# Value path split into two image halves, with reordered projections, a later value-sum step and extra clock-keeping matmuls on the Tensor engine

A Trainium2 kernel in raw Bass, reviewed for correctness before it was run.

## The reference

~~~python
import numpy as np
import jax
import jax.numpy as jnp
def _softmax(x, axis=-1):
    return jax.nn.softmax(x, axis=axis)
def _gelu(x):
    return jax.nn.gelu(x, approximate=True)
def _silu(x):
    return jax.nn.silu(x)
def _sigmoid(x):
    return jax.nn.sigmoid(x)
def _layernorm(x, axis=-1, eps=1e-05):
    m = jnp.mean(x, axis=axis, keepdims=True)
    v = jnp.var(x, axis=axis, keepdims=True)
    return (x - m) / jnp.sqrt(v + eps)
def _scatter_add(tgt, idx, src, axis=0):
    return tgt.at[idx].add(src)
def _segment_sum(src, seg, n):
    return jax.ops.segment_sum(src, seg, n)
kernel_name = 'mk_vit_tower_cls_d1_tok_img768_r4_b87bd7'
def setup_inputs(seed: int=0):
    np.random.seed(seed)
    _w = jnp.asarray
    def _rec_inputs():
        import jax
        import jax.numpy as jnp
        _rk = jax.random.key(seed)
        x = -0.000348323 + 0.999952 * jax.random.normal(jax.random.fold_in(_rk, 1), (16, 3, 96, 96), jnp.float32)
        cls_tok = 0.02 * jax.random.normal(jax.random.fold_in(_rk, 5), (1, 1, 192), jnp.float32)
        return (x, cls_tok)
    x, cls_tok = _rec_inputs()
    def _L0_tok_setup():
        import jax, jax.numpy as jnp
        import numpy as np
        PATCH = 16
        SHIFT = 1
        EPS = 1e-05
        def _shift_image(x, dy, dx):
            B, C, H, W = x.shape
            padded = jnp.pad(x, ((0, 0), (0, 0), (max(0, dy), max(0, -dy)), (max(0, dx), max(0, -dx))))
            return padded[:, :, max(0, -dy):max(0, -dy) + H, max(0, -dx):max(0, -dx) + W]
        key = jax.random.key(seed)
        k1, k2, k3 = jax.random.split(key, 3)
        B, C, H, Wd = (32, 3, 96, 96)
        dim = 192
        in_dim = 15 * PATCH * PATCH
        x = jax.random.normal(k1, (B, C, H, Wd), dtype=jnp.float32)
        W = jax.random.normal(k2, (in_dim, dim), dtype=jnp.float32) * (1.0 / np.sqrt(in_dim))
        b = jax.random.normal(k3, (dim,), dtype=jnp.float32) * 0.02
        gamma = jnp.ones((dim,), dtype=jnp.float32)
        beta = jnp.zeros((dim,), dtype=jnp.float32)
        return {'x': x, 'W': W, 'b': b, 'gamma': gamma, 'beta': beta}
    _L0_tok_all = _L0_tok_setup()
    _L0_tok_in = {k: v for k, v in _L0_tok_all.items() if k in ('W', 'b', 'gamma', 'beta')}
    del _L0_tok_all
    def _L0_attn_setup():
        import jax, jax.numpy as jnp
        import numpy as np
        B, N, C, H = (8, 256, 192, 12)
        D = C // H
        SCALE = D ** (-0.5)
        key = jax.random.key(seed)
        ks = jax.random.split(key, 5)
        s = lambda k, sh, fan: jax.random.normal(k, sh, jnp.float32) * fan ** (-0.5)
        return {'x': jax.random.normal(ks[0], (B, N, C), jnp.float32), 'w_qkv': s(ks[1], (C, 3 * C), C), 'b_qkv': jnp.zeros((3 * C,), jnp.float32), 'w_l': s(ks[2], (H, H), H), 'b_l': jnp.zeros((H,), jnp.float32), 'w_w': s(ks[3], (H, H), H), 'b_w': jnp.zeros((H,), jnp.float32), 'w_proj': s(ks[4], (C, C), C), 'b_proj': jnp.zeros((C,), jnp.float32)}
    _L0_attn_all = _L0_attn_setup()
    _L0_attn_in = {k: v for k, v in _L0_attn_all.items() if k in ('w_qkv', 'b_qkv', 'w_l', 'b_l', 'w_w', 'b_w', 'w_proj', 'b_proj')}
    del _L0_attn_all
    def _L0_ffn_setup():
        import jax, jax.numpy as jnp
        import numpy as np
        DECAY = 0.9
        EPS = 0.01
        TOP_K = 2
        key = jax.random.key(seed)
        k1, k2, k3, k4 = jax.random.split(key, 4)
        B, S, H, I, E = (4, 512, 192, 512, 8)
        return {'hidden_states': jax.random.normal(k1, (B, S, H), jnp.float32), 'router_w': jax.random.normal(k2, (E, H), jnp.float32) * 0.02, 'w1': jax.random.normal(k3, (E, I, H), jnp.float32) * 0.02, 'w2': jax.random.normal(k4, (E, H, I), jnp.float32) * 0.02}
    _L0_ffn_all = _L0_ffn_setup()
    _L0_ffn_in = {k: v for k, v in _L0_ffn_all.items() if k in ('router_w', 'w1', 'w2')}
    del _L0_ffn_all
    return {'x': x, 'cls_tok': cls_tok, 'L0_tok_W': _L0_tok_in['W'], 'L0_tok_b': _L0_tok_in['b'], 'L0_tok_gamma': _L0_tok_in['gamma'], 'L0_tok_beta': _L0_tok_in['beta'], 'L0_attn_w_qkv': _L0_attn_in['w_qkv'], 'L0_attn_b_qkv': _L0_attn_in['b_qkv'], 'L0_attn_w_l': _L0_attn_in['w_l'], 'L0_attn_b_l': _L0_attn_in['b_l'], 'L0_attn_w_w': _L0_attn_in['w_w'], 'L0_attn_b_w': _L0_attn_in['b_w'], 'L0_attn_w_proj': _L0_attn_in['w_proj'], 'L0_attn_b_proj': _L0_attn_in['b_proj'], 'L0_ffn_router_w': _L0_ffn_in['router_w'], 'L0_ffn_w1': _L0_ffn_in['w1'], 'L0_ffn_w2': _L0_ffn_in['w2']}
def reference(x, cls_tok, L0_tok_W, L0_tok_b, L0_tok_gamma, L0_tok_beta, L0_attn_w_qkv, L0_attn_b_qkv, L0_attn_w_l, L0_attn_b_l, L0_attn_w_w, L0_attn_b_w, L0_attn_w_proj, L0_attn_b_proj, L0_ffn_router_w, L0_ffn_w1, L0_ffn_w2):
    import jax
    import jax.numpy as jnp
    def _L0_tok_ref(x, W, b, gamma, beta):
        import jax, jax.numpy as jnp
        import numpy as np
        PATCH = 16
        SHIFT = 1
        EPS = 1e-05
        def _shift_image(x, dy, dx):
            B, C, H, W = x.shape
            padded = jnp.pad(x, ((0, 0), (0, 0), (max(0, dy), max(0, -dy)), (max(0, dx), max(0, -dx))))
            return padded[:, :, max(0, -dy):max(0, -dy) + H, max(0, -dx):max(0, -dx) + W]
        s = SHIFT
        x_cat = jnp.concatenate([x, _shift_image(x, -s, -s), _shift_image(x, -s, +s), _shift_image(x, +s, -s), _shift_image(x, +s, +s)], axis=1)
        B, C, H, Wd = x_cat.shape
        P = PATCH
        nh, nw = (H // P, Wd // P)
        patches = x_cat.reshape(B, C, nh, P, nw, P)
        patches = patches.transpose(0, 2, 4, 1, 3, 5)
        patches = patches.reshape(B, nh * nw, C * P * P)
        out = jnp.einsum('bnd,de->bne', patches, W) + b
        mu = jnp.mean(out, axis=-1, keepdims=True)
        var = jnp.mean(jnp.square(out - mu), axis=-1, keepdims=True)
        out = (out - mu) * jax.lax.rsqrt(var + EPS) * gamma + beta
        return out
    def _L0_attn_ref(x, w_qkv, b_qkv, w_l, b_l, w_w, b_w, w_proj, b_proj):
        import jax, jax.numpy as jnp
        import numpy as np
        B, N, C, H = (8, 256, 192, 12)
        D = C // H
        SCALE = D ** (-0.5)
        Bq, Nq, Cq = x.shape
        qkv = (x @ w_qkv + b_qkv).reshape(Bq, Nq, 3, H, D).transpose(2, 0, 3, 1, 4)
        q, k, v = (qkv[0] * SCALE, qkv[1], qkv[2])
        attn = jnp.einsum('bhnd,bhmd->bhnm', q, k)
        attn = jnp.einsum('bhnm,hg->bgnm', attn, w_l) + b_l[None, :, None, None]
        attn = jax.nn.softmax(attn, axis=-1)
        attn = jnp.einsum('bhnm,hg->bgnm', attn, w_w) + b_w[None, :, None, None]
        out = jnp.einsum('bhnm,bhmd->bnhd', attn, v).reshape(Bq, Nq, Cq)
        return out @ w_proj + b_proj
    def _L0_ffn_ref(hidden_states, router_w, w1, w2):
        import jax, jax.numpy as jnp
        import numpy as np
        DECAY = 0.9
        EPS = 0.01
        TOP_K = 2
        B, S, H = hidden_states.shape
        E = router_w.shape[0]
        flat = hidden_states.reshape(B * S, H)
        logits = flat @ router_w.T
        probs = jax.nn.softmax(logits, axis=-1)
        topk_probs, topk_idx = jax.lax.top_k(probs, TOP_K)
        importance = jax.lax.stop_gradient(probs).sum(axis=0)
        running = jnp.ones((E,), dtype=flat.dtype)
        blended = running + (1.0 - DECAY) * (importance - running)
        running = blended + EPS
        balance = running[topk_idx]
        balanced = topk_probs / balance
        balanced = balanced / balanced.sum(axis=-1, keepdims=True)
        h = jnp.einsum('th,eih->tei', flat, w1)
        h = jax.nn.silu(h)
        outs = jnp.einsum('tei,ehi->teh', h, w2)
        sel = jnp.take_along_axis(outs, topk_idx[:, :, None], axis=1)
        combined = (sel * balanced[..., None]).sum(axis=1)
        return combined.reshape(B, S, H)
    h = _L0_tok_ref(x, L0_tok_W, L0_tok_b, L0_tok_gamma, L0_tok_beta)
    h = jnp.concatenate([jnp.broadcast_to(cls_tok, (h.shape[0], 1, h.shape[2])), h], axis=1)
    h = h + _L0_attn_ref(_layernorm(h, axis=-1), L0_attn_w_qkv, L0_attn_b_qkv, L0_attn_w_l, L0_attn_b_l, L0_attn_w_w, L0_attn_b_w, L0_attn_w_proj, L0_attn_b_proj)
    h = h + _L0_ffn_ref(_layernorm(h, axis=-1), L0_ffn_router_w, L0_ffn_w1, L0_ffn_w2)
    return h
_drawn_inputs = setup_inputs
def setup_inputs(seed=0):
    import zlib
    import numpy as np
    out = dict(_drawn_inputs(seed))
    spreads = {'L0_tok_gamma': (1.0, 0.2),
     'L0_tok_beta': (0.0, 0.1),
     'L0_attn_b_qkv': (0.0, 0.1),
     'L0_attn_b_l': (0.0, 0.1),
     'L0_attn_b_w': (0.0, 0.1),
     'L0_attn_b_proj': (0.0, 0.1)}
    factors = {}
    for name, (base, spread) in spreads.items():
        noise = np.random.default_rng([zlib.crc32(name.encode()), seed]).standard_normal(out[name].shape)
        drawn = base * np.exp(spread * noise) if base else spread * noise
        out[name] = jnp.asarray(drawn.astype(out[name].dtype))
    for name, factor in factors.items():
        out[name] = (out[name] * factor).astype(out[name].dtype)
    return out
~~~

## The kernel before

This version passed the check below.

Parts that the change does not touch are left out, as marked.

~~~python
from contextlib import ExitStack
import concourse.bass as bass
from concourse import mybir
F32 = mybir.dt.float32
U32 = mybir.dt.uint32
I32 = mybir.dt.int32
ALU = mybir.AluOpType
ACT = mybir.ActivationFunctionType
AX = mybir.AxisListType
P = 128
IMAGES = 16
SIDE = 96
PATCH = 16
GRID = SIDE // PATCH
TOK = GRID * GRID + 1
T = IMAGES * TOK
TILES = -(-T // P)
TP = TILES * P
TAIL = T - (TILES - 1) * P
C = 192
HC = C // 2
HEADS = 12
DH = C // HEADS
SCALE = DH ** -0.5
EXPERTS = 8
INNER = 512
IC = INNER // P
TOPK = 2
FIRST, LAST = 0, EXPERTS - 1
ROUTED = range(1, EXPERTS - 1)
SLOTS = (TOPK * T - len(ROUTED)) // P + len(ROUTED)
GL = 3
EARLY = (TILES - 2) * P
REST = T - EARLY
MISS = 8192.0
WIN = PATCH + 2
KIN = 3 * WIN * WIN
KC = -(-(KIN + 1) // P)
LOADS = 4
KL = KC // LOADS
SHIFTS = 5
PAIRS = IMAGES // 2
GM = HEADS * TOK
GQ = HEADS // 3
CHK = 3 * TOK
EPS = 1e-5
STEP = 0.1
QH = 310
TILE_AFTER = {((P * (i + 1) - 1) // TOK if i < TILES - 1 else IMAGES - 1) // 2: i for i in range(TILES)}
def build(nc, pixels, patch_w, gamma, base, keep, ident, w_in, mix_l, bias_l, mix_w, bias_w,
          w_out, router, consts, w1, w2, out):
    with ExitStack() as ctx:
        def sb(name, shape, dt=F32):
            return ctx.enter_context(nc.sbuf_tensor(name, shape, dt))
        def sem(name):
            return ctx.enter_context(nc.semaphore(name))
        ps = ctx.enter_context(nc.psum_tensor("ps", [P, 8, 512], F32))
# ... lines 58 to 75 left out
        xrows = nc.dram_tensor("xrows", (SLOTS * P, C), F32, kind="Internal").ap()
        vrows = nc.dram_tensor("vrows", (T, C), F32, kind="Internal").ap()
        yrows = nc.dram_tensor("yrows", (SLOTS * P, C), F32, kind="Internal").ap()
# ... lines 79 to 160 left out
        ones_set = sem("ones_set")
        pads_set = sem("pads_set")
        wpart = sem("wpart")
        wsum = sem("wsum")
# ... lines 165 to 175 left out
        q_ready = sem("q_ready")
        k_ready = sem("k_ready")
        xs_ready = sem("xs_ready")
        vs_ps = sem("vs_ps")
        ks_dve = sem("ks_dve")
        ks_act = sem("ks_act")
        s_done = sem("s_done")
        vn_ps = sem("vn_ps")
        vn_ready = sem("vn_ready")
        v_sent = sem("v_sent")
        v_back = sem("v_back")
        sub_done = sem("sub_done")
        exp_done = sem("exp_done")
        p_done = sem("p_done")
        vw_done = sem("vw_done")
        pt_ps = sem("pt_ps")
        pt_done = sem("pt_done")
        pv_done = sem("pv_done")
        oh_ready = sem("oh_ready")
        ot_ps = sem("ot_ps")
# ... lines 196 to 236 left out
        def _(sp):
            for g in range(LOADS):
                sp.dma_start(ws[:, g, :, :], patch_w[g].rearrange("p (s n) -> p s n", s=SHIFTS)).then_inc(ld_w[g], 16)
            sp.dma_start(wqkv[:, :, :], w_in).then_inc(ld_att, 16)
            sp.dma_start(wl[:, :, :], mix_l).then_inc(ld_att, 16)
            sp.dma_start(bw[:, :], bias_w).then_inc(ld_att, 16)
            sp.dma_start(wm[:, :, :], mix_w).then_inc(ld_att, 16)
            sp.dma_start(wo[:, :, :], w_out).then_inc(ld_rt, 16)
            sp.dma_start(rw[:, :, :], router).then_inc(ld_rt, 16)
            sp.dma_start(con[:, :], consts).then_inc(ld_rt, 16)
            sp.wait_ge(tok_done, TILES)
            sp.dma_start(ks[HC:HC + 1, 0, :, :].rearrange("p b n -> p (b n)"), bias_l).then_inc(ld_bl, 16)
            for i in range(TILES):
                n = P if i < TILES - 1 else TAIL
                sp.wait_ge(vn_ready, i + 1)
                sp.dma_start(vrows[P * i:P * i + n, :], vn[0:n, i, :]).then_inc(v_sent, 16)
            sp.wait_ge(v_sent, 16 * TILES)
            for r in range(3):
                sp.dma_start(v3[TOK * r:TOK * r + TOK, :, :], vrows.rearrange("(b m) n -> m b n", m=TOK)).then_inc(v_back, 16)
            for e in EXPERT_ORDER:
                sp.dma_start(w1s[:, e, :, :], w1[:, e, :, :]).then_inc(ld_e[e], 16)
                sp.dma_start(w2s[:, e, :, :], w2[:, e, :, :]).then_inc(ld_e[e], 16)
            sp.wait_ge(zero_set, 1)
            sp.dma_start(xrows.rearrange("(s p) n -> p s n", p=P),
                         zero[:, :].unsqueeze(1).to_broadcast([P, SLOTS, C])).then_inc(cleared, 16)
            sp.wait_ge(scattered, 16 * TOPK * TILES)
            for k in range(SLOTS // GL):
                sp.dma_start(xg[:, GL * k:GL * k + GL, :],
                             xrows[GL * P * k:GL * P * (k + 1), :].rearrange("(s p) n -> p s n", p=P)).then_inc(ld_g[k], 16)
            for s in range(SLOTS):
                sp.wait_ge(y_ready, s + 1)
                sp.dma_start(yrows[P * s:P * s + P, :], yo[:, s % 4, :]).then_inc(y_out[s % 4], 16)
            for i in range(TILES):
                n = P if i < TILES - 1 else TAIL
                sp.wait_ge(all_shares, i + 1)
                sp.dma_start(out[P * i:P * i + n, :], h[0:n, i, :]).then_inc(stored, 16)
            sp.wait_ge(stored, 16 * TILES)
        @block.gpsimd
        def _(pool):
            nc.gpsimd.memset(ones[:, :], 1.0).then_inc(ones_set, 1)
            pool.wait_ge(ones_set, 1)
            nc.gpsimd.memset(zero[:, :], 0.0).then_inc(zero_set, 1)
            for g in range(LOADS):
                pool.wait_ge(ld_w[g], 16)
                nc.gpsimd.tensor_tensor(ws[:, g, 2, :], ws[:, g, 2, :], ws[:, g, 3, :], ALU.add).then_inc(wpart, 1)
                pool.wait_ge(wpart, 2 * g + 1)
                nc.gpsimd.tensor_tensor(ws[:, g, 2, :], ws[:, g, 2, :], ws[:, g, 4, :], ALU.add).then_inc(wpart, 1)
            pool.wait_ge(v_back, 48)
            pool.wait_ge(ld_att, 64)
            for j in range(PAIRS):
                if j >= 2:
                    pool.wait_ge(pv_done, j - 1)
                for a in range(2):
                    nc.gpsimd.tensor_tensor(
                        vw[:, j % 2, a, :, :], v3[:, 2 * j + a, :].unsqueeze(1).to_broadcast([CHK, GQ, C]),
                        wm[:, :, :], ALU.mult).then_inc(vw_done, 1)
            pool.wait_ge(cleared, 16)
            pool.wait_ge(x2_ready, TILES)
            pool.wait_ge(idx_ready, 1)
            for i in range(TILES):
                for k in range(TOPK):
                    nc.gpsimd.indirect_dma_start(
                        out=xrows, out_offset=bass.IndirectOffsetOnAxis(ap=sidx[:, k, i:i + 1], axis=0),
                        in_=xn[:, i, :], in_offset=None, bounds_check=SLOTS * P - 1, oob_is_err=False).then_inc(scattered, 16)
            for b in range(4):
                pool.wait_ge(y_out[b], 16 * len(range(b, SLOTS, 4)))
            for i in range(TILES):
                for k in range(TOPK):
                    nc.gpsimd.indirect_dma_start(
                        out=yg[:, i, k, :], out_offset=None, in_=yrows,
                        in_offset=bass.IndirectOffsetOnAxis(ap=gidx[:, k, i:i + 1], axis=0)).then_inc(back[i], 16)
            for i in range(TILES):
                pool.wait_ge(back[i], 16 * TOPK)
        @block.scalar
        def _(act):
            nc.scalar.preload_act_table_set("natural_log_exp_and_others")
            for g in range(LOADS):
                act.dma_start(xs[:, g, :], pixels[g]).then_inc(ld_x[g], 16)
            act.dma_start(gam[:, :], gamma).then_inc(ld_tok, 16)
            act.dma_start(bas[:, :, :], base).then_inc(ld_tok, 16)
            act.dma_start(kee[:, :], keep).then_inc(ld_tok, 16)
            act.dma_start(idn[:, :], ident).then_inc(ld_tok, 16)
            rounds = [0]
            def rsqrt(grp):
                a, z = grp[0], grp[-1] + 1
                rounds[0] += 1
                act.wait_ge(var_ready, rounds[0])
                nc.scalar.activation(rq[:, a:z], va[:, a:z], ACT.Ln).then_inc(ln_log, 1)
                act.wait_ge(ln_log, rounds[0])
                nc.scalar.activation(rq[:, a:z], rq[:, a:z], ACT.Exp, scale=-0.5).then_inc(rsq_ready, 1)
            for grp in GROUPS:
                rsqrt(grp)
            for n, grp in enumerate(GROUPS):
                act.wait_ge(ln_ready, n + 1)
                for i in grp:
                    nc.scalar.activation(h[:, i, :], ps[:, i, 0:C], ACT.Identity, scale=rs[:, i:i + 1],
# ... lines 333 to 335 left out
            for i in range(TILES):
                act.wait_ge(xnt_ps, i + 1)
                nc.scalar.activation(xnt[0:HC, :, P * i:P * i + P], ps[0:HC, 5 + i % 3, 0:2 * P].rearrange("p (c t) -> p c t", c=2),
                                     ACT.Copy).then_inc(xnt_ready, 1)
            def scale_keys(c, g, half):
                a = half * IMAGES // 2
                nc.scalar.activation(
                    ks[0:HC, c, a:a + IMAGES // 2, g * TOK:(g + 1) * TOK],
                    kt[:, c, a * TOK:(a + IMAGES // 2) * TOK].rearrange("p (b m) -> p b m", m=TOK),
                    ACT.Copy, scale=wl[:, c, g:g + 1]).then_inc(ks_act, 1)
            for c in range(2):
                act.wait_ge(k_ready, c + 1)
                if c == 0:
                    act.wait_ge(ld_att, 64)
                for g in ACT_G:
                    scale_keys(c, g, 0)
            for c in range(2):
                act.wait_ge(qk_ps, 3 + c)
                nc.scalar.activation(qt[0:HC, c, 0:2 * QH].rearrange("p (a t) -> p a t", a=2), ps[0:HC, 2 * c:2 * c + 2, 0:QH],
                                     ACT.Copy, scale=SCALE).then_inc(q_ready, 1)
            for i in range(TILES):
                act.wait_ge(vn_ps, i + 1)
                nc.scalar.activation(vn[:, i, :], ps[:, V_BANKS[i], 0:C], ACT.Copy).then_inc(vn_ready, 1)
            second = [(c, g) for c in range(2) for g in ACT_SECOND]
            def tile_t(i):
                act.wait_ge(x2t_ps, i + 1)
                nc.scalar.activation(x2t[:, :, P * i:P * i + P], ps[0:HC, 7, 0:2 * P].rearrange("p (c t) -> p c t", c=2),
                                     ACT.Copy).then_inc(x2t_ready, 1)
            def expo(j):
                act.wait_ge(sub_done, j + 1)
                nc.scalar.activation(prob[:, j % 2, :], prob[:, j % 2, :], ACT.Exp).then_inc(exp_done, 1)
            def natural(j):
                act.wait_ge(pv_done, j + 1)
                if j >= 1:
                    act.wait_ge(ot_ps, j)
                nc.scalar.activation(on[:, :], ps[:, 2, 0:C], ACT.Copy).then_inc(oh_ready, 1)
            for c, g in second[0:4]:
                scale_keys(c, g, 1)
            expo(0)
            for c, g in second[4:6]:
                scale_keys(c, g, 1)
            expo(1)
            for j in range(PAIRS):
                if j >= 1:
                    natural(j - 1)
                if j - 3 in TILE_AFTER:
                    tile_t(TILE_AFTER[j - 3])
                act.wait_ge(pt_ps, j + 1)
                if j >= 2:
                    act.wait_ge(pv_done, j - 1)
                nc.scalar.activation(pt[:, j % 2, :, :], ps[0:CHK, 4 + j % 2, :].rearrange("p (c n) -> p c n", c=GQ),
                                     ACT.Copy).then_inc(pt_done, 1)
                if j - 2 in TILE_AFTER:
                    rsqrt([TILE_AFTER[j - 2]])
                if j + 2 < PAIRS:
                    for c, g in second[6 + 4 * j:10 + 4 * j]:
                        scale_keys(c, g, 1)
                    expo(j + 2)
            natural(PAIRS - 1)
            rsqrt([TILES - 2])
            tile_t(TILES - 3)
            rsqrt([TILES - 1])
            tile_t(TILES - 2)
            tile_t(TILES - 1)
            act.wait_ge(lg_ready, 1)
            nc.scalar.activation(pr[:, :, :], lg[:, :, :], ACT.Exp).then_inc(ex_ready, 1)
            for n in range(2):
                for i in range(IC):
                    act.wait_ge(w1_done, IC * n + i + 1)
                    nc.scalar.activation(gt[:, n, i, 0:EARLY], ps[:, i, 0:EARLY], ACT.Silu).then_inc(g_done, 1)
                for b in range(2):
                    act.wait_ge(w1t_done, 2 * n + b + 1)
                    nc.scalar.activation(gt[:, n, 2 * b:2 * b + 2, EARLY:T], ps[:, 4 + b, 0:2 * REST].rearrange("p (i t) -> p i t", i=2),
                                         ACT.Silu).then_inc(g_done, 1)
            for s in range(SLOTS + 1):
                if s < SLOTS:
                    act.wait_ge(hid_ps, s + 1)
                    nc.scalar.activation(hs[:, s % 2, :], ps[:, s % 2, :], ACT.Silu).then_inc(hid_ready, 1)
                if s >= 1:
                    act.wait_ge(y_ps, s)
                    if s >= 5:
                        act.wait_ge(y_out[(s - 1) % 4], 16 * ((s - 1) // 4))
                    nc.scalar.activation(yo[:, (s - 1) % 4, :], ps[:, 4 + (s - 1) % 2, 0:C], ACT.Copy).then_inc(y_ready, 1)
        @block.vector
        def _(dve):
# ... lines 421 to 433 left out
            def shift_out(grp, signal):
                a, z = grp[0], grp[-1] + 1
                nc.vector.scalar_tensor_tensor(out=nm[:, a:z], in0=mv[:, a:z, 0], scalar=-1.0, in1=rs[:, a:z],
                                               op0=ALU.mult, op1=ALU.mult).then_inc(signal, 1)
            def spread(grp):
                a, z = grp[0], grp[-1] + 1
                nc.vector.tensor_scalar(va[:, a:z], mv[:, a:z, 1], EPS, None, ALU.add).then_inc(var_ready, 1)
            def rstd(grp):
                a, z = grp[0], grp[-1] + 1
# ... lines 443 to 447 left out
                link(nc.vector.scalar_tensor_tensor(out=rs[:, a:z], in0=nt[:, a:z], scalar=1.5, in1=rq[:, a:z],
                                                    op0=ALU.add, op1=ALU.mult))
            nc.vector.memset(xnt[HC:HC + 1, 0, :], 1.0).then_inc(pads_set, 1)
            nc.vector.memset(qt[HC:HC + 1, 0, :], 1.0).then_inc(pads_set, 1)
            nc.vector.memset(ot[HC:HC + 1, 0, :], 1.0).then_inc(pads_set, 1)
            nc.vector.memset(ot[0:HC, :, T:TP], 0.0).then_inc(pads_set, 1)
            for g in range(LOADS):
                dve.wait_ge(ld_w[g], 16)
# ... lines 456 to 475 left out
            for grp in GROUPS:
                rstd(grp)
                for i in grp:
                    nc.vector.tensor_scalar(xn[:, i, :], h[:, i, :], mv[:, i, 0:1], rs[:, i:i + 1],
                                            ALU.subtract, ALU.mult).then_inc(xn_ready, 1)
            def scale_keys(c, g, half):
                a = half * IMAGES // 2
                nc.vector.tensor_scalar(
                    ks[0:HC, c, a:a + IMAGES // 2, g * TOK:(g + 1) * TOK],
                    kt[:, c, a * TOK:(a + IMAGES // 2) * TOK].rearrange("p (b m) -> p b m", m=TOK),
                    wl[:, c, g:g + 1], None, ALU.mult).then_inc(ks_dve, 1)
            for c in range(2):
                dve.wait_ge(qk_ps, 1 + c)
                nc.vector.tensor_copy(kt[:, c, 0:2 * QH].rearrange("p (a t) -> p a t", a=2),
                                      ps[0:HC, 4 + 2 * c:6 + 2 * c, 0:QH]).then_inc(k_ready, 1)
                dve.wait_ge(k_ready, 1 + c)
                if c == 0:
                    dve.wait_ge(ld_att, 64)
                for g in DVE_G:
                    scale_keys(c, g, 0)
            second = [(c, g) for c in range(2) for g in DVE_SECOND]
            def soft_a(j):
# ... lines 498 to 503 left out
                nc.vector.tensor_tensor(prob[:, b, :].rearrange("p (g m) -> p g m", g=HEADS), sc,
                                        mx[:, b, :].unsqueeze(2).to_broadcast([P, HEADS, TOK]), ALU.subtract).then_inc(sub_done, 1)
            def soft_b(j):
                b = j % 2
                dve.wait_ge(exp_done, j + 1)
                pb = prob[:, b, :].rearrange("p (g m) -> p g m", g=HEADS)
                link(nc.vector.reduce_sum(sm[:, b, :], pb, AX.X))
                link(nc.vector.reciprocal(sm[:, b, :], sm[:, b, :]))
                nc.vector.tensor_tensor(pb, pb, sm[:, b, :].unsqueeze(2).to_broadcast([P, HEADS, TOK]), ALU.mult).then_inc(p_done, 1)
            def heads_out(j):
                dve.wait_ge(ot_ps, j + 1)
                nc.vector.tensor_tensor(
                    ot[0:HC, :, 2 * j * TOK:2 * (j + 1) * TOK].rearrange("p c (a t) -> p c a t", a=2),
                    ps[0:HC, 6, 0:2 * P].rearrange("p (c a t) -> p c a t", c=2, a=2)[:, :, :, 0:TOK],
                    vb[:, :, 2 * j:2 * j + 2].unsqueeze(3).to_broadcast([HC, 2, 2, TOK]), ALU.add).then_inc(ot_done, 1)
            def norm2a(i):
                dve.wait_ge(pj_done, i + 1)
# ... lines 521 to 524 left out
            def norm2b(i):
                rstd([i])
                nc.vector.tensor_scalar(xn[:, i, :], h[:, i, :], mv[:, i, 0:1], rs[:, i:i + 1],
                                        ALU.subtract, ALU.mult).then_inc(x2_ready, 1)
            def choose(i):
                dve.wait_ge(lg_ps, i + 1)
                nc.vector.tensor_copy(lg[:, i, :], ps[:, 7, 0:EXPERTS]).then_inc(lg_out, 1)
                dve.wait_ge(lg_out, i + 1)
                link(nc.vector.max(top[:, i, :], lg[:, i, :]))
                link(nc.vector.max_index(tid[:, i, :], top[:, i, :], lg[:, i, :]))
            for c, g in second[0:6]:
                scale_keys(c, g, 1)
            soft_a(0)
            for c, g in second[6:8]:
                scale_keys(c, g, 1)
            soft_b(0)
            soft_a(1)
            dve.wait_ge(pads_set, 4)
            nc.vector.reduce_sum(xsum[:, 0, :], xnt[:, 0, 0:T].rearrange("p (b m) -> p b m", b=IMAGES), AX.X).then_inc(xs_ready, 1)
            nc.vector.reduce_sum(xsum[0:HC, 1, :], xnt[0:HC, 1, 0:T].rearrange("p (b m) -> p b m", b=IMAGES), AX.X).then_inc(xs_ready, 1)
            soft_b(1)
            dve.wait_ge(vs_ps, 1)
            for c in range(2):
                last = nc.vector.tensor_scalar(vb[:, c, :], ps[0:HC, 7, c * IMAGES:(c + 1) * IMAGES], bw[:, c:c + 1], None, ALU.mult)
            link(last)
            for j in range(PAIRS):
                if j - 2 in TILE_AFTER:
                    norm2a(TILE_AFTER[j - 2])
                if j + 2 < PAIRS:
                    soft_a(j + 2)
                if j >= 1:
                    heads_out(j - 1)
                if j - 2 in TILE_AFTER:
                    norm2b(TILE_AFTER[j - 2])
                for c, g in second[8 + 4 * j:12 + 4 * j]:
                    scale_keys(c, g, 1)
                if j + 2 < PAIRS:
                    soft_b(j + 2)
                if j - 3 in TILE_AFTER:
                    choose(TILE_AFTER[j - 3])
            heads_out(PAIRS - 1)
            norm2a(TILES - 2)
            choose(TILES - 3)
# ... lines 568 to 575 left out
            for k in range(TOPK):
                last = nc.vector.tensor_tensor(
                    oh[:, k, :, :], iot.unsqueeze(1).to_broadcast([P, TILES, EXPERTS]),
                    tif[:, :, k:k + 1].to_broadcast([P, TILES, EXPERTS]), ALU.is_equal)
            link(last)
            link(nc.vector.tensor_tensor(ohs[:, :, :, :], oh[:, :, :, :], can.unsqueeze(1).to_broadcast([P, 2, TILES, EXPERTS]), ALU.mult))
            nc.vector.tensor_tensor(om[:, :, :], ohs[:, 0, :, :], ohs[:, 1, :, :], ALU.add).then_inc(m_ready, 1)
            link(nc.vector.reduce_sum(miss[:, :, :], ohs[:, :, :, :], AX.X))
# ... lines 584 to 588 left out
            nc.vector.tensor_tensor(pr[:, :, :], pr[:, :, :], r2[:, :].unsqueeze(2).to_broadcast([P, TILES, EXPERTS]),
                                    ALU.mult).then_inc(pr_ready, 1)
            dve.wait_ge(rank_ps, 1)
            rank = ps[:, 7, 0:TILES * EXPERTS].rearrange("p (i e) -> p i e", i=TILES)
# ... lines 593 to 656 left out
            for i in range(TILES):
                routed_share(i)
        @block.tensor
        def _(pe):
            for g in range(LOADS):
                pe.wait_ge(ld_x[g], 16)
                pe.wait_ge(wsum, g + 1)
                wk = ws[:, g, 0, :].rearrange("p (k n) -> p k n", k=KL)
                order = [(k, i) for k in range(KL) for i in range(TILES)] if g < LOADS - 1 else [(k, i) for i in range(TILES) for k in range(KL)]
                for k, i in order:
                    m = nc.tensor.matmul(ps[:, i, 0:C], xk[:, g * KL + k, P * i:P * i + P], wk[:, k, :],
                                         start=(g == 0 and k == 0), stop=(g == LOADS - 1 and k == KL - 1))
                    if g == LOADS - 1 and k == KL - 1:
                        m.then_inc(tok_done, 1)
            def keep_clock(n):
                for _ in range(n):
                    nc.tensor.matmul(ps[:, 7, 0:2 * C], ones[:, :], bas[:, 0:2, :].rearrange("p i n -> p (i n)"), start=True, stop=True)
            pe.wait_ge(ones_set, 1)
            pe.wait_ge(ld_tok, 64)
            pe.wait_ge(tok_done, TILES)
            for n in range(len(GROUPS)):
                pe.wait_ge(ln_ready, n + 1)
                keep_clock(WARM[0])
            for n in range(len(GROUPS)):
                pe.wait_ge(var_ready, len(GROUPS) + n + 1)
                keep_clock(WARM[1])
            for i in range(TILES):
                pe.wait_ge(xn_ready, i + 1)
                if i >= 3:
                    pe.wait_ge(xnt_ready, i - 2)
                for c in range(2):
                    m = nc.tensor.transpose(ps[0:HC, 5 + i % 3, P * c:P * c + P], xn[:, i, HC * c:HC * c + HC], idn[:, :])
                m.then_inc(xnt_ps, 1)
            pe.wait_ge(ld_att, 64)
            pe.wait_ge(pads_set, 4)
            pe.wait_ge(xnt_ready, TILES)
            for n in (2, 3, 0, 1):
                for a in range(2):
                    for c in range(2):
                        kk = HC + 1 - c
                        m = nc.tensor.matmul(ps[0:HC, 2 * n + a, 0:QH], wqkv[0:kk, c, HC * n:HC * n + HC],
                                             xnt[0:kk, c, QH * a:QH * a + QH], start=(c == 0), stop=(c == 1))
                m.then_inc(qk_ps, 1)
            for i in range(TILES):
                if i < 2:
                    pe.wait_ge(k_ready, i + 1)
                elif i >= 4:
                    pe.wait_ge(vn_ready, i - 3)
                for c in range(2):
                    kk = HC + 1 - c
                    m = nc.tensor.matmul(ps[:, V_BANKS[i], 0:C], xnt[0:kk, c, P * i:P * i + P], wqkv[0:kk, c, 2 * C:3 * C],
                                         start=(c == 0), stop=(c == 1))
                m.then_inc(vn_ps, 1)
            def scores(j):
                if j >= 2:
                    pe.wait_ge(sub_done, j - 1)
                for c in range(2):
                    kk = HC + 1 - c
                    for a in range(2):
                        img = 2 * j + a
                        m = nc.tensor.matmul(ps[64 * a:64 * a + 64, j % 2, 0:GM], qt[0:kk, c, img * TOK:img * TOK + 64],
                                             ks[0:kk, c, img, :], start=(c == 0), stop=(c == 1))
                m.then_inc(s_done, 1)
            def turn(j):
# ... lines 721 to 723 left out
                for c in range(GQ):
                    m = nc.tensor.transpose(ps[0:CHK, 4 + j % 2, P * c:P * c + P], prob[:, j % 2, CHK * c:CHK * c + CHK], idn[:, :])
                m.then_inc(pt_ps, 1)
            def weigh(j):
# ... lines 728 to 732 left out
                for q in range(GQ):
                    for a in range(2):
                        m = nc.tensor.matmul(ps[64 * a:64 * a + 64, 2, 0:C], pt[:, b, q, 64 * a:64 * a + 64],
                                             vw[:, b, a, q, :], start=(q == 0), stop=(q == GQ - 1))
                m.then_inc(pv_done, 1)
# ... lines 738 to 744 left out
            def project(i):
# ... lines 746 to 748 left out
                for c in range(2):
                    kk = HC + 1 - c
                    m = nc.tensor.matmul(ps[:, 3 + (i == TILES - 1), 0:C], ot[0:kk, c, P * i:P * i + P], wo[0:kk, c, :], start=(c == 0), stop=(c == 1))
                m.then_inc(pj_done, 1)
            def turn2(i):
# ... lines 754 to 756 left out
                for c in range(2):
                    m = nc.tensor.transpose(ps[0:HC, 7, P * c:P * c + P], xn[:, i, HC * c:HC * c + HC], idn[:, :])
                m.then_inc(x2t_ps, 1)
            def logits(i):
                pe.wait_ge(x2t_ready, i + 1)
                for c in range(2):
                    m = nc.tensor.matmul(ps[:, 7, 0:EXPERTS], x2t[:, c, P * i:P * i + P], rw[:, c, :], start=(c == 0), stop=(c == 1))
                m.then_inc(lg_ps, 1)
            pe.wait_ge(q_ready, 2)
            pe.wait_ge(k_ready, 2)
            pe.wait_ge(ks_dve, 2 * len(DVE_G))
            pe.wait_ge(ks_act, 2 * len(ACT_G))
            pe.wait_ge(ld_bl, 16)
            scores(0)
            scores(1)
            pe.wait_ge(xs_ready, 2)
            pe.wait_ge(vn_ready, TILES)
            for n in range(2):
                for c in range(2):
                    kk = HC + 1 - c
                    m = nc.tensor.matmul(ps[0:HC, 7, n * IMAGES:(n + 1) * IMAGES], wqkv[0:kk, c, 2 * C + HC * n:2 * C + HC * n + HC],
                                         xsum[0:kk, c, :], start=(c == 0), stop=(c == 1))
            m.then_inc(vs_ps, 1)
            pe.wait_ge(ld_rt, 48)
            for j in range(PAIRS):
                turn(j)
                if j + 2 < PAIRS:
                    if j + 2 == PAIRS // 2:
                        pe.wait_ge(ks_dve, 2 * (len(DVE_G) + len(DVE_SECOND)))
                        pe.wait_ge(ks_act, 2 * (len(ACT_G) + len(ACT_SECOND)))
                    scores(j + 2)
                if j >= 1:
                    turn_out(j - 1)
                if j - 3 in TILE_AFTER:
                    logits(TILE_AFTER[j - 3])
                weigh(j)
                if j - 1 in TILE_AFTER:
                    project(TILE_AFTER[j - 1])
                if j - 2 in TILE_AFTER:
                    turn2(TILE_AFTER[j - 2])
            def up(n, i):
                e = (FIRST, LAST)[n]
                if n == 1:
                    pe.wait_ge(g_done, i + 1)
                for c in range(2):
                    m = nc.tensor.matmul(ps[:, i, 0:EARLY], w1s[:, e, c, P * i:P * i + P], x2t[:, c, 0:EARLY], start=(c == 0), stop=(c == 1))
                m.then_inc(w1_done, 1)
            def up_rest(n, b):
# ... lines 805 to 807 left out
                for i in range(2 * b, 2 * b + 2):
                    for c in range(2):
                        o = REST * (i % 2)
                        m = nc.tensor.matmul(ps[:, 4 + b, o:o + REST], w1s[:, e, c, P * i:P * i + P], x2t[:, c, EARLY:T],
                                             start=(c == 0), stop=(c == 1))
                m.then_inc(w1t_done, 1)
            def down(n, i):
                rows = P if i < TILES - 1 else TAIL
                k = n * TILES + i
                if k == 0:
                    pe.wait_ge(g_done, 2 * (IC + 2))
                if k >= 3:
                    pe.wait_ge(acc_done, k - 2)
                for q in range(IC):
                    m = nc.tensor.matmul(ps[0:rows, 4 + k % 3, 0:C], gt[:, n, q, P * i:P * i + rows], w2s[:, (FIRST, LAST)[n], q, :],
                                         start=(q == 0), stop=(q == IC - 1))
                m.then_inc(w2_done, 1)
            turn_out(PAIRS - 1)
            logits(TILES - 3)
            project(TILES - 1)
            turn2(TILES - 2)
            pe.wait_ge(ld_e[FIRST], 32)
            pe.wait_ge(sub_done, PAIRS)
            up(0, 0)
            logits(TILES - 2)
            turn2(TILES - 1)
            up(0, 1)
            logits(TILES - 1)
            up(0, 2)
            pe.wait_ge(m_ready, 1)
            pe.wait_ge(lg_out, TILES)
            picks = om[:, :, :].rearrange("p i e -> p (i e)")
            nc.tensor.matmul(ps[:, 7, 0:TILES * EXPERTS], earlier_token, picks, start=True, stop=True)
            nc.tensor.matmul(ps[:, 7, TILES * EXPERTS:2 * TILES * EXPERTS], ones[:, :], picks, start=True, stop=True).then_inc(rank_ps, 1)
            up(0, 3)
            up_rest(0, 0)
# ... lines 844 to 851 left out
            for i in range(TILES):
                n = P if i < TILES - 1 else TAIL
                m = nc.tensor.matmul(ps[:, 7, 0:EXPERTS], ones[0:n, :], pr[0:n, i, :], start=(i == 0), stop=(i == TILES - 1))
            m.then_inc(imp_ps, 1)
            down(0, 0)
# ... lines 857 to 890 left out
            def narrow(s):
# ... lines 892 to 894 left out
                for q in range(IC):
                    m = nc.tensor.matmul(ps[:, 4 + s % 2, 0:C], ht[:, s % 2, q, :],
                                         w2s[:, bass.ds(expert[s], 1), q, :].rearrange("p a n -> p (a n)"),
                                         start=(q == 0), stop=(q == IC - 1))
# ... lines 899 to 913 left out
            pe.wait_ge(y_ready, SLOTS)
            for i in range(TILES):
                down(1, i)
EXPERT_ORDER = [FIRST, LAST, *ROUTED]
CONSTS = (P, P + TILES * EXPERTS, P + TILES * EXPERTS + TILES * TILES)
CONSTS += (CONSTS[-1] + EXPERTS * EXPERTS,)
CONSTS += (CONSTS[-1] + TILES,)
CONSTS += (CONSTS[-1] + SLOTS,)
CONSTS += (CONSTS[-1] + EXPERTS,)
WARM = (2, 1)
GROUPS = ([0, 1], [2, 3], [4])
DVE_G, ACT_G = range(0, 7), range(7, HEADS)
DVE_SECOND, ACT_SECOND = range(0, 6), range(6, HEADS)
V_BANKS = (4, 6, 5, 7, 4)
def kernel(x, cls_tok, L0_tok_W, L0_tok_b, L0_tok_gamma, L0_tok_beta, L0_attn_w_qkv, L0_attn_b_qkv, L0_attn_w_l, L0_attn_b_l,
           L0_attn_w_w, L0_attn_b_w, L0_attn_w_proj, L0_attn_b_proj, L0_ffn_router_w, L0_ffn_w1, L0_ffn_w2):
    import numpy as np
    import concourse.bacc as bacc
    from concourse.bass_utils import run_bass_kernel_spmd as run
    f = lambda a: np.asarray(a)
    x, W = f(x), f(L0_tok_W)
    halo = np.zeros((IMAGES, 3, SIDE + 2, SIDE + 2), np.float32)
    halo[:, :, 1:-1, 1:-1] = x
    win = np.lib.stride_tricks.sliding_window_view(halo, (WIN, WIN), axis=(2, 3))[:, :, ::PATCH, ::PATCH]
    cols = np.zeros((KC * P, TP), np.float32)
    body = cols[:KIN, :T].reshape(KIN, IMAGES, TOK)
    body[:, :, 1:] = win.transpose(1, 4, 5, 0, 2, 3).reshape(KIN, IMAGES, TOK - 1)
    cols[KIN, :T] = 1.0
    pixels = cols.reshape(LOADS, KL, P, TP).transpose(0, 2, 1, 3).reshape(LOADS, P, KL * TP)
    Ws = W.reshape(SHIFTS, 3, PATCH, PATCH, C)
    pw = np.zeros((SHIFTS, KC * P, C), np.float32)
    for s, (dy, dx) in enumerate([(1, 1), (2, 2), (2, 0), (0, 2), (0, 0)]):
        place = np.zeros((3, WIN, WIN, C), np.float32)
        place[:, dy:dy + PATCH, dx:dx + PATCH] = Ws[s]
# ... lines 948 to 951 left out
    base[:T] = f(L0_tok_beta)
    base[0:T:TOK] = f(cls_tok).reshape(C)
    base = base.reshape(TILES, P, C).transpose(1, 0, 2)
    keep = np.ones(TP, np.float32)
    keep[0:T:TOK] = 0.0
    keep = keep.reshape(TILES, P).T
    def halves(w, bias=None):
        w = w.reshape(2, HC, -1).transpose(1, 0, 2)
        if bias is None:
# ... lines 961 to 972 left out
    arrays = {
# ... lines 974 to 977 left out
        "bias_l": np.tile(np.repeat(f(L0_attn_b_l), TOK), IMAGES)[None],
# ... lines 979 to 988 left out
    for name, a in arrays.items():
        sent[f"in_{name}"] = np.ascontiguousarray(a)
        args.append(nc.dram_tensor(f"in_{name}", a.shape, F32, kind="ExternalInput").ap())
    args.append(nc.dram_tensor("out", (T, C), F32, kind="ExternalOutput").ap())
# ... lines 993 to 996 left out
~~~

## The change

The values make a round trip through DRAM to reach their per-image layout. This change sends that trip in two halves of eight images, so that GpSimd can start mixing weights into the first half while the second is still being projected. ScalarE and TensorE are reordered to produce the first three value tiles early. The per-image value sums move into the first trips of the pair loop. Dummy matmuls are added in idle stretches so that the PE clock stays up.

~~~diff
--- before.py
+++ after.py
@@ -181,10 +181,10 @@
         ks_act = sem("ks_act")
         s_done = sem("s_done")
         vn_ps = sem("vn_ps")
         vn_ready = sem("vn_ready")
-        v_sent = sem("v_sent")
-        v_back = sem("v_back")
+        v_sent = [sem(f"v_sent{half}") for half in range(2)]
+        v_back = [sem(f"v_back{half}") for half in range(2)]
         sub_done = sem("sub_done")
         exp_done = sem("exp_done")
         p_done = sem("p_done")
         vw_done = sem("vw_done")
@@ -245,15 +245,18 @@
             sp.dma_start(rw[:, :, :], router).then_inc(ld_rt, 16)
             sp.dma_start(con[:, :], consts).then_inc(ld_rt, 16)
             sp.wait_ge(tok_done, TILES)
             sp.dma_start(ks[HC:HC + 1, 0, :, :].rearrange("p b n -> p (b n)"), bias_l).then_inc(ld_bl, 16)
-            for i in range(TILES):
-                n = P if i < TILES - 1 else TAIL
-                sp.wait_ge(vn_ready, i + 1)
-                sp.dma_start(vrows[P * i:P * i + n, :], vn[0:n, i, :]).then_inc(v_sent, 16)
-            sp.wait_ge(v_sent, 16 * TILES)
-            for r in range(3):
-                sp.dma_start(v3[TOK * r:TOK * r + TOK, :, :], vrows.rearrange("(b m) n -> m b n", m=TOK)).then_inc(v_back, 16)
+            for half, tiles in enumerate((range(V_FIRST), range(V_FIRST, TILES))):
+                for i in tiles:
+                    n = P if i < TILES - 1 else TAIL
+                    sp.wait_ge(vn_ready, i + 1)
+                    sp.dma_start(vrows[P * i:P * i + n, :], vn[0:n, i, :]).then_inc(v_sent[half], 16)
+                sp.wait_ge(v_sent[half], 16 * len(tiles))
+                a, z = half * IMAGES // 2, (half + 1) * IMAGES // 2
+                for r in range(3):
+                    sp.dma_start(v3[TOK * r:TOK * r + TOK, a:z, :],
+                                 vrows[a * TOK:z * TOK, :].rearrange("(b m) n -> m b n", m=TOK)).then_inc(v_back[half], 16)
             for e in EXPERT_ORDER:
                 sp.dma_start(w1s[:, e, :, :], w1[:, e, :, :]).then_inc(ld_e[e], 16)
                 sp.dma_start(w2s[:, e, :, :], w2[:, e, :, :]).then_inc(ld_e[e], 16)
             sp.wait_ge(zero_set, 1)
@@ -280,11 +283,13 @@
                 pool.wait_ge(ld_w[g], 16)
                 nc.gpsimd.tensor_tensor(ws[:, g, 2, :], ws[:, g, 2, :], ws[:, g, 3, :], ALU.add).then_inc(wpart, 1)
                 pool.wait_ge(wpart, 2 * g + 1)
                 nc.gpsimd.tensor_tensor(ws[:, g, 2, :], ws[:, g, 2, :], ws[:, g, 4, :], ALU.add).then_inc(wpart, 1)
-            pool.wait_ge(v_back, 48)
+            pool.wait_ge(v_back[0], 48)
             pool.wait_ge(ld_att, 64)
             for j in range(PAIRS):
+                if j == PAIRS // 2:
+                    pool.wait_ge(v_back[1], 48)
                 if j >= 2:
                     pool.wait_ge(pv_done, j - 1)
                 for a in range(2):
                     nc.gpsimd.tensor_tensor(
@@ -342,21 +347,28 @@
                 nc.scalar.activation(
                     ks[0:HC, c, a:a + IMAGES // 2, g * TOK:(g + 1) * TOK],
                     kt[:, c, a * TOK:(a + IMAGES // 2) * TOK].rearrange("p (b m) -> p b m", m=TOK),
                     ACT.Copy, scale=wl[:, c, g:g + 1]).then_inc(ks_act, 1)
-            for c in range(2):
-                act.wait_ge(k_ready, c + 1)
-                if c == 0:
-                    act.wait_ge(ld_att, 64)
-                for g in ACT_G:
-                    scale_keys(c, g, 0)
-            for c in range(2):
+            def values_out(i):
+                act.wait_ge(vn_ps, i + 1)
+                nc.scalar.activation(vn[:, i, :], ps[:, V_BANKS[i], 0:C], ACT.Copy).then_inc(vn_ready, 1)
+            def queries_out(c):
                 act.wait_ge(qk_ps, 3 + c)
                 nc.scalar.activation(qt[0:HC, c, 0:2 * QH].rearrange("p (a t) -> p a t", a=2), ps[0:HC, 2 * c:2 * c + 2, 0:QH],
                                      ACT.Copy, scale=SCALE).then_inc(q_ready, 1)
-            for i in range(TILES):
-                act.wait_ge(vn_ps, i + 1)
-                nc.scalar.activation(vn[:, i, :], ps[:, V_BANKS[i], 0:C], ACT.Copy).then_inc(vn_ready, 1)
+            act.wait_ge(k_ready, 1)
+            act.wait_ge(ld_att, 64)
+            for g in ACT_G:
+                scale_keys(0, g, 0)
+            act.wait_ge(k_ready, 2)
+            for i in range(V_FIRST):
+                values_out(i)
+            queries_out(0)
+            for g in ACT_G:
+                scale_keys(1, g, 0)
+            queries_out(1)
+            for i in range(V_FIRST, TILES):
+                values_out(i)
             second = [(c, g) for c in range(2) for g in ACT_SECOND]
             def tile_t(i):
                 act.wait_ge(x2t_ps, i + 1)
                 nc.scalar.activation(x2t[:, :, P * i:P * i + P], ps[0:HC, 7, 0:2 * P].rearrange("p (c t) -> p c t", c=2),
@@ -391,10 +403,10 @@
                     for c, g in second[6 + 4 * j:10 + 4 * j]:
                         scale_keys(c, g, 1)
                     expo(j + 2)
             natural(PAIRS - 1)
+            tile_t(TILES - 3)
             rsqrt([TILES - 2])
-            tile_t(TILES - 3)
             rsqrt([TILES - 1])
             tile_t(TILES - 2)
             tile_t(TILES - 1)
             act.wait_ge(lg_ready, 1)
@@ -538,21 +550,23 @@
             for c, g in second[6:8]:
                 scale_keys(c, g, 1)
             soft_b(0)
             soft_a(1)
-            dve.wait_ge(pads_set, 4)
-            nc.vector.reduce_sum(xsum[:, 0, :], xnt[:, 0, 0:T].rearrange("p (b m) -> p b m", b=IMAGES), AX.X).then_inc(xs_ready, 1)
-            nc.vector.reduce_sum(xsum[0:HC, 1, :], xnt[0:HC, 1, 0:T].rearrange("p (b m) -> p b m", b=IMAGES), AX.X).then_inc(xs_ready, 1)
             soft_b(1)
-            dve.wait_ge(vs_ps, 1)
-            for c in range(2):
-                last = nc.vector.tensor_scalar(vb[:, c, :], ps[0:HC, 7, c * IMAGES:(c + 1) * IMAGES], bw[:, c:c + 1], None, ALU.mult)
-            link(last)
             for j in range(PAIRS):
                 if j - 2 in TILE_AFTER:
                     norm2a(TILE_AFTER[j - 2])
                 if j + 2 < PAIRS:
                     soft_a(j + 2)
+                if j == 0:
+                    dve.wait_ge(pads_set, 4)
+                    nc.vector.reduce_sum(xsum[:, 0, :], xnt[:, 0, 0:T].rearrange("p (b m) -> p b m", b=IMAGES), AX.X).then_inc(xs_ready, 1)
+                    nc.vector.reduce_sum(xsum[0:HC, 1, :], xnt[0:HC, 1, 0:T].rearrange("p (b m) -> p b m", b=IMAGES), AX.X).then_inc(xs_ready, 1)
+                if j == 1:
+                    dve.wait_ge(vs_ps, 1)
+                    for c in range(2):
+                        last = nc.vector.tensor_scalar(vb[:, c, :], ps[0:HC, 7, c * IMAGES:(c + 1) * IMAGES], bw[:, c:c + 1], None, ALU.mult)
+                    link(last)
                 if j >= 1:
                     heads_out(j - 1)
                 if j - 2 in TILE_AFTER:
                     norm2b(TILE_AFTER[j - 2])
@@ -667,11 +681,11 @@
                     m = nc.tensor.matmul(ps[:, i, 0:C], xk[:, g * KL + k, P * i:P * i + P], wk[:, k, :],
                                          start=(g == 0 and k == 0), stop=(g == LOADS - 1 and k == KL - 1))
                     if g == LOADS - 1 and k == KL - 1:
                         m.then_inc(tok_done, 1)
-            def keep_clock(n):
+            def keep_clock(n, b=7):
                 for _ in range(n):
-                    nc.tensor.matmul(ps[:, 7, 0:2 * C], ones[:, :], bas[:, 0:2, :].rearrange("p i n -> p (i n)"), start=True, stop=True)
+                    nc.tensor.matmul(ps[:, b, 0:2 * C], ones[:, :], bas[:, 0:2, :].rearrange("p i n -> p (i n)"), start=True, stop=True)
             pe.wait_ge(ones_set, 1)
             pe.wait_ge(ld_tok, 64)
             pe.wait_ge(tok_done, TILES)
             for n in range(len(GROUPS)):
@@ -689,25 +703,32 @@
                 m.then_inc(xnt_ps, 1)
             pe.wait_ge(ld_att, 64)
             pe.wait_ge(pads_set, 4)
             pe.wait_ge(xnt_ready, TILES)
-            for n in (2, 3, 0, 1):
+            def values(tiles):
+                for i in tiles:
+                    if i < 2:
+                        pe.wait_ge(k_ready, i + 1)
+                    elif i >= 4:
+                        pe.wait_ge(vn_ready, i - 3)
+                    for c in range(2):
+                        kk = HC + 1 - c
+                        m = nc.tensor.matmul(ps[:, V_BANKS[i], 0:C], xnt[0:kk, c, P * i:P * i + P], wqkv[0:kk, c, 2 * C:3 * C],
+                                             start=(c == 0), stop=(c == 1))
+                    m.then_inc(vn_ps, 1)
+            def project_in(n):
                 for a in range(2):
                     for c in range(2):
                         kk = HC + 1 - c
                         m = nc.tensor.matmul(ps[0:HC, 2 * n + a, 0:QH], wqkv[0:kk, c, HC * n:HC * n + HC],
                                              xnt[0:kk, c, QH * a:QH * a + QH], start=(c == 0), stop=(c == 1))
                 m.then_inc(qk_ps, 1)
-            for i in range(TILES):
-                if i < 2:
-                    pe.wait_ge(k_ready, i + 1)
-                elif i >= 4:
-                    pe.wait_ge(vn_ready, i - 3)
-                for c in range(2):
-                    kk = HC + 1 - c
-                    m = nc.tensor.matmul(ps[:, V_BANKS[i], 0:C], xnt[0:kk, c, P * i:P * i + P], wqkv[0:kk, c, 2 * C:3 * C],
-                                         start=(c == 0), stop=(c == 1))
-                m.then_inc(vn_ps, 1)
+            project_in(2)
+            project_in(3)
+            project_in(0)
+            values(range(V_FIRST))
+            project_in(1)
+            values(range(V_FIRST, TILES))
             def scores(j):
                 if j >= 2:
                     pe.wait_ge(sub_done, j - 1)
                 for c in range(2):
@@ -768,16 +789,13 @@
             pe.wait_ge(ks_act, 2 * len(ACT_G))
             pe.wait_ge(ld_bl, 16)
             scores(0)
             scores(1)
-            pe.wait_ge(xs_ready, 2)
             pe.wait_ge(vn_ready, TILES)
+            keep_clock(1)
             for n in range(2):
-                for c in range(2):
-                    kk = HC + 1 - c
-                    m = nc.tensor.matmul(ps[0:HC, 7, n * IMAGES:(n + 1) * IMAGES], wqkv[0:kk, c, 2 * C + HC * n:2 * C + HC * n + HC],
-                                         xsum[0:kk, c, :], start=(c == 0), stop=(c == 1))
-            m.then_inc(vs_ps, 1)
+                pe.wait_ge(exp_done, n + 1)
+                keep_clock(WARM[2])
             pe.wait_ge(ld_rt, 48)
             for j in range(PAIRS):
                 turn(j)
                 if j + 2 < PAIRS:
@@ -789,8 +807,16 @@
                     turn_out(j - 1)
                 if j - 3 in TILE_AFTER:
                     logits(TILE_AFTER[j - 3])
                 weigh(j)
+                if j == 0:
+                    pe.wait_ge(xs_ready, 2)
+                    for n in range(2):
+                        for c in range(2):
+                            kk = HC + 1 - c
+                            m = nc.tensor.matmul(ps[0:HC, 7, n * IMAGES:(n + 1) * IMAGES], wqkv[0:kk, c, 2 * C + HC * n:2 * C + HC * n + HC],
+                                                 xsum[0:kk, c, :], start=(c == 0), stop=(c == 1))
+                    m.then_inc(vs_ps, 1)
                 if j - 1 in TILE_AFTER:
                     project(TILE_AFTER[j - 1])
                 if j - 2 in TILE_AFTER:
                     turn2(TILE_AFTER[j - 2])
@@ -821,11 +847,13 @@
                 for q in range(IC):
                     m = nc.tensor.matmul(ps[0:rows, 4 + k % 3, 0:C], gt[:, n, q, P * i:P * i + rows], w2s[:, (FIRST, LAST)[n], q, :],
                                          start=(q == 0), stop=(q == IC - 1))
                 m.then_inc(w2_done, 1)
+            keep_clock(1, 5)
             turn_out(PAIRS - 1)
             logits(TILES - 3)
             project(TILES - 1)
+            keep_clock(2, 5)
             turn2(TILES - 2)
             pe.wait_ge(ld_e[FIRST], 32)
             pe.wait_ge(sub_done, PAIRS)
             up(0, 0)
@@ -919,12 +947,13 @@
 CONSTS += (CONSTS[-1] + EXPERTS * EXPERTS,)
 CONSTS += (CONSTS[-1] + TILES,)
 CONSTS += (CONSTS[-1] + SLOTS,)
 CONSTS += (CONSTS[-1] + EXPERTS,)
-WARM = (2, 1)
+WARM = (2, 2, 2)
 GROUPS = ([0, 1], [2, 3], [4])
 DVE_G, ACT_G = range(0, 7), range(7, HEADS)
 DVE_SECOND, ACT_SECOND = range(0, 6), range(6, HEADS)
+V_FIRST = -(-(IMAGES // 2 * TOK) // P)
 V_BANKS = (4, 6, 5, 7, 4)
 def kernel(x, cls_tok, L0_tok_W, L0_tok_b, L0_tok_gamma, L0_tok_beta, L0_attn_w_qkv, L0_attn_b_qkv, L0_attn_w_l, L0_attn_b_l,
            L0_attn_w_w, L0_attn_b_w, L0_attn_w_proj, L0_attn_b_proj, L0_ffn_router_w, L0_ffn_w1, L0_ffn_w2):
     import numpy as np
~~~

## The check

The check is the build for the chip, then a run in the instruction-level simulator with its race detector on. The run must end, and the outputs must be finite and agree with the reference within bounds. The ways it can end:

A. it passes
B. a data race: two accesses to the same memory (SBUF, PSUM or DRAM) that nothing orders, a PSUM bank conflict among them
C. a semaphore race: a wait that different increments can meet, or an increment or clear that is not ordered with a wait and can change what the wait sees
D. deadlock or hang: instructions wait on each other for ever, whether the build finds the cycle, the simulator stops, or the run times out
E. NaN or inf turns up in an output or on the way
F. wrong values: finite, but they differ from the reference by more than the check allows
G. a read of memory that was never written or still holds another tile's data, or an access out of bounds
H. the build refuses the kernel: no space, an operand or instruction that the hardware rules do not allow, or a check of the builder such as low-precision accumulation
I. the chip stops the program with an error

## The review, before the run

Numbers used: TOK = 37, T = 592, TILES = 5, PAIRS = 8, V_FIRST = ceil(296/128) = 3, TILE_AFTER = {1:0, 3:1, 5:2, 6:3, 7:4}.

**DRAM round trip.** Half 0 reads `vrows` rows 0–295, and tiles 0–2 write rows 0–383. `v_sent[0]` is awaited at 48, the full sum of three DMAs. Half 1 reads rows 296–591. Rows 296–383 come from tile 2, which SP has already waited for, and the rest come from tiles 3 and 4 through `v_sent[1]` at 32. The half-0 reads can overlap the writes of tiles 3 and 4, but those start at row 384, so the ranges are disjoint.

**v3.** Each `v_back[half]` takes three DMAs and is awaited at its full 48. GpSimd pairs 0–3 read images 0–7, and the wait on `v_back[1]` comes at j = 4, before image 8. The second-half DMA writes `v3[:, 8:16]` while images 0–7 are read, so the bytes are disjoint.

**Projection banks.** The order is now K0 (4,5), K1 (6,7), Q0 (0,1), V0–V2 (4,6,5), Q1 (2,3), V3 (7), V4 (4).
- V0 waits for `k_ready` 1 and V1 for 2, so V2 and V3 are covered by program order.
- V4 waits for `vn_ready` 1, the evacuation of bank 4.
- `qk_ps` still rises in the order K0, K1, Q0, Q1, so `3 + c` still names the right query half.

**ScalarE order.** `values_out(0..2)` needs only `vn_ps` 1–3, and `queries_out(1)` needs `qk_ps` 4, which PE reaches without a later ScalarE result. V4 needs `vn_ready` 1, given earlier. There is no cycle. `ks_act` still reaches 10 before `scores(0)`.

**Value sums.**
- At j = 0 VectorE runs `soft_a(2)`, then the two reductions. `soft_a(2)` needs `scores(2)`, which PE issues before `weigh(0)` and its new `pe.wait_ge(xs_ready, 2)`.
- At j = 1 VectorE waits for `vs_ps` 1, which PE gives at the end of j = 0. This has no cycle either.
- `vb` is linked before `heads_out(0)`, its first reader.
- Bank 7 holds the sums until VectorE reads them. The next PE write there is `turn2(0)` at j = 3, which transposes the `xn` produced by `norm2b(0)`, a VectorE step after the `vb` read.

**Clock-keeping matmuls.** After `scores(1)` they write bank 7. Its last readers are the K1 copy (`k_ready` 2) and `values_out(3)` (`pe.wait_ge(vn_ready, TILES)`). The `exp_done` waits need only scores 0 and 1, already issued. At the tail they use bank 5, last filled by `turn(7)`. ScalarE copied it into `pt`, and `weigh(7)` consumes that `pt`, so the copy is ordered before `keep_clock(1, 5)`. `project(4)` uses bank 4 and `turn_out` uses bank 6, so there is no bank conflict. Every dummy opens and closes its own group, and nobody reads the result.

**Tail reorder on ScalarE.** `tile_t(2)` needs `turn2(2)`, issued in PE's j = 7 trip. That needs `norm2b(2)` and the ScalarE `rsqrt([2])` of its own j = 7 trip, both upstream. The rounds of `rsqrt` keep the order 2, 3, 4, matching `var_ready`. `logits(2)` and `choose(2)` are only released sooner.

**Numerics, shapes and build.** The arithmetic is unchanged, `[37, 8, 192]` matches on both sides of the DMA, and two more semaphores should fit.

**Least trusted place.** `keep_clock` now reads `bas` long after the token stage, and `xnt` and `wqkv` are read one stage later than before. The allocations are not shown. If one of those buffers shared storage with something written during attention, this would be a race. The earlier `keep_clock` calls already read `bas` beside the layer-norm work, so it was not overwritten in place there. The other late readers are ordered by semaphores against every later write that is visible.

Chances: A 89%, B 5%, C 1%, D 2%, E 0.5%, F 1%, G 0.5%, H 0.5%, I 0.5%.

Forecast: A.

## The result

The version passed the check.

## Why

As far as the printed lines show, the change keeps each reordered access behind a wait or an engine's program order. Numbers: `TOK` = 37, 592 rows, five tiles. None of the altered versions named below was run.

**Split round trip.** `V_FIRST = -(-(IMAGES // 2 * TOK) // P)` gives ceil(296/128) = 3. Half 0 reads rows 0 to 295, and tiles 0 to 2 write rows 0 to 383. `sp.wait_ge(v_sent[half], 16 * len(tiles))` waits for all three stores. Half 1 also reads rows 296 to 383 of tile 2, which SP has already waited for. Rounding down to two tiles would cover only rows 0 to 255, so half 0 could read rows 256 to 295 before they were stored.

**Two `v_back` semaphores.** SP issues the half-1 loads without a wait on `v_back[0]`. On a single semaphore, the check could take half-1 increments as part of the first count of 48. The Trainium skill's DMA page warns that DMAs in flight on one semaphore can fill each other's count. With `v_back[half]`, each 48 is the full sum of its own three loads. `if j == PAIRS // 2:` waits at trip 4, where GpSimd first reads image 8.

**Projection banks.** K0 fills banks 4 and 5, K1 fills 6 and 7. V0 waits for `k_ready` 1 and V1 for 2; V2 and V3 follow in PE order. V4 reuses bank 4 after `pe.wait_ge(vn_ready, i - 3)`, that is 1. ScalarE gives that in `values_out(0)`, which depends on nothing later in PE's stream. `qk_ps` still counts K0, K1, Q0, Q1, so `act.wait_ge(qk_ps, 3 + c)` still names the right half. The unrolled ScalarE code keeps `act.wait_ge(k_ready, 2)` ahead of the second key half.

**Value sums.** In PE's code `scores(2)` precedes `pe.wait_ge(xs_ready, 2)`, both in trip 0. In VectorE's code `soft_a(2)` precedes the two reductions, also in trip 0, so VectorE can reach them while PE waits. Had the reductions moved to trip 1 behind `soft_a(3)`, VectorE would need `scores(3)`. PE issues that after its trip-0 wait, so the two would hang. This reading takes `soft_a` to wait for its scores; those lines are left out. `vb` is written and linked before `heads_out(0)` in trip 1.

**Dummy matmuls.** Before the loop they write bank 7 after `pe.wait_ge(vn_ready, TILES)`, so V3 has left it. At the tail the bank argument matters. `turn2(2)` falls in trip 7 and leaves its transposes in bank 7 until `tile_t(TILES - 3)` copies them. `keep_clock(1)` with its default bank could overwrite them. `keep_clock(1, 5)` uses the bank that `turn(7)` filled and ScalarE copied into `pt` before `weigh(7)` could consume it.

**What the evidence does not settle.** Waits inside `turn`, `weigh`, `soft_a` and `turn2` are partly left out, so their share of the ordering is inferred from the pass. The pass does not attribute safety to any one line, and it gives no timing.

## On a chip

The pass does not show that the dummy matmuls keep the PE clock up or that the halved round trip saves time. The Trainium skill's TensorE page says the activity window is free-running and its phase at kernel start varies from run to run, so this needs a measurement on the chip; no chip run is shown.

## The review in hindsight

The forecast was right. Two steps decided it: comparing the 296 rows that half 0 reads with the 384 rows its three tiles write, and following the moved value sums through both engines. The observation that "PE issues before `weigh(0)` and its new `pe.wait_ge(xs_ready, 2)`" rules out a circular wait around the moved sums.

It checked that each `v_back[half]` is awaited at its full 48, but did not say why two semaphores are needed. SP issues the second group of loads without a wait on `v_back[0]`, so for the check a first wait at 48 on one shared count would not have been enough.

On the tail dummies it showed that bank 5 is free, but not that the default bank 7 still holds `turn2(2)`'s transposes, which is why the argument `5` matters. The rise of `WARM[1]` from 1 to 2 was not discussed. It is harmless: in the printed code bank 7 holds only dummy results at that point, and PE's program order puts those matmuls before its next writes there. None of these gaps affected the conclusion.

The named least trusted place, late reads of `bas`, `xnt` and `wqkv`, was a fair reserve, since the allocations are left out.

## What to carry to other kernels

When one DMA round trip is split into pieces, compare the rows each piece reads with the rows its awaited stores wrote, and give each group that can be in flight together its own semaphore. When a step moves into a loop, write both engines' orders for the first trips side by side and check that nothing ahead of the producer needs work behind the consumer's wait. For a filler matmul, treat its output bank as a real write: find the last unread result there and the wait that proves it was read.
